# A change to a kernel

A Trainium2 kernel in Tile. Each change is traced through the code before it is run; then its result is given, and at the end why.

## The inputs

From the reference program:

~~~python
kernel_name = 'mk_adj_preln_d2_adj_512_32636e'
def setup_inputs(seed: int = 0):
    np.random.seed(seed)
    _w = jnp.asarray
    def _rec_inputs():
        import jax
        import jax.numpy as jnp
        _gk = jax.random.key(seed)
        x = 7.22e-05 + 1 * jax.random.normal(jax.random.fold_in(_gk, 1), (64, 256, 512), jnp.float32)
        _w = (1.0 + jnp.arange(256, dtype=jnp.float32)) ** -0.5
        _w = _w / _w.mean()
        _pij = jnp.clip(0.015625 * _w[:, None] * _w[None, :], 0.0, 1.0)
        _a = jax.random.uniform(jax.random.fold_in(_gk, 2), (256, 256)) < _pij
        _a = jnp.logical_or(_a, jnp.eye(256, dtype=bool))
        adj = _a.astype(jnp.int32)
        return x, adj
    x, adj = _rec_inputs()
    def _L0_gnn_setup():
        import jax, jax.numpy as jnp
        import numpy as np
        B, N, D = (8, 2048, 512)
        NEG_SLOPE = 0.2
        key = jax.random.key(seed)
        k1, k2, k3, k4, k5 = jax.random.split(key, 5)
        x = jax.random.normal(k1, (B, N, D), dtype=jnp.float32)
        adj = jax.random.randint(k2, (N, N), 0, 2, dtype=jnp.int32)
        adj = jnp.maximum(adj, jnp.eye(N, dtype=jnp.int32))
        W = jax.random.normal(k3, (D, D), dtype=jnp.float32) * (1.0 / np.sqrt(D))
        a_src = jax.random.normal(k4, (D,), dtype=jnp.float32) * (1.0 / np.sqrt(D))
        a_dst = jax.random.normal(k5, (D,), dtype=jnp.float32) * (1.0 / np.sqrt(D))
        return {'x': x, 'adj': adj, 'W': W, 'a_src': a_src, 'a_dst': a_dst}
    _L0_gnn_all = _L0_gnn_setup()
    _L0_gnn_in = {k: v for k, v in _L0_gnn_all.items() if k in ('W', 'a_src', 'a_dst', )}
    del _L0_gnn_all
    def _L1_gnn_setup():
        import jax, jax.numpy as jnp
        import numpy as np
        D_MODEL = 512
        NUM_HEADS = 8
        D_HEAD = D_MODEL // NUM_HEADS
        B, N = (4, 2048)
        key = jax.random.key(seed)
        ks = jax.random.split(key, 10)
        s = 1.0 / np.sqrt(D_MODEL)
        inp = {'h': jax.random.normal(ks[0], (B, N, D_MODEL), dtype=jnp.float32), 'adj': jax.random.randint(ks[1], (N, N), 0, 2, dtype=jnp.int32), 'Wq': jax.random.uniform(ks[2], (D_MODEL, D_MODEL), jnp.float32, -s, s), 'bq': jax.random.uniform(ks[3], (D_MODEL,), jnp.float32, -s, s), 'Wk': jax.random.uniform(ks[4], (D_MODEL, D_MODEL), jnp.float32, -s, s), 'bk': jax.random.uniform(ks[5], (D_MODEL,), jnp.float32, -s, s), 'Wv': jax.random.uniform(ks[6], (D_MODEL, D_MODEL), jnp.float32, -s, s), 'bv': jax.random.uniform(ks[7], (D_MODEL,), jnp.float32, -s, s), 'Wo': jax.random.uniform(ks[8], (D_MODEL, D_MODEL), jnp.float32, -s, s), 'bo': jax.random.uniform(ks[9], (D_MODEL,), jnp.float32, -s, s)}
        return inp
    _L1_gnn_all = _L1_gnn_setup()
    _L1_gnn_in = {k: v for k, v in _L1_gnn_all.items() if k in ('Wq', 'bq', 'Wk', 'bk', 'Wv', 'bv', 'Wo', 'bo', )}
    del _L1_gnn_all
    return {
        "x": x,
        "adj": adj,
        "L0_gnn_W": _L0_gnn_in["W"],
        "L0_gnn_a_src": _L0_gnn_in["a_src"],
        "L0_gnn_a_dst": _L0_gnn_in["a_dst"],
        "L1_gnn_Wq": _L1_gnn_in["Wq"],
        "L1_gnn_bq": _L1_gnn_in["bq"],
        "L1_gnn_Wk": _L1_gnn_in["Wk"],
        "L1_gnn_bk": _L1_gnn_in["bk"],
        "L1_gnn_Wv": _L1_gnn_in["Wv"],
        "L1_gnn_bv": _L1_gnn_in["bv"],
        "L1_gnn_Wo": _L1_gnn_in["Wo"],
        "L1_gnn_bo": _L1_gnn_in["bo"],
    }
~~~

## The kernel

This version passes the check below. Parts that the changes do not touch are left out, as marked.

~~~python
from contextlib import ExitStack
from functools import partial
import concourse.bass as bass
import concourse.tile as tile
from concourse import mybir
from concourse.masks import make_identity
from concourse._compat import with_exitstack
F32 = mybir.dt.float32
I32 = mybir.dt.int32
AF = mybir.ActivationFunctionType
ALU = mybir.AluOpType
AX = mybir.AxisListType
PSUM = bass.MemoryType.PSUM
P = 128
HEADS = 8
NEG_SLOPE = 0.2
EPS = 1e-5
MASKED = -3.0e38
FLOOR = -1.0e30
GB = 1
Q = 32
END = object()
# ... lines 23 to 40 left out
):
    nc = tc.nc
    B, N, D = x.shape
    NC = N // P
    DC = D // P
    NT = GB * NC
    TOK = NT * P
    G = B // GB
    DH = D // HEADS
    HD = D // 2
    SCALE = 1.0 / DH**0.5
    assert D == 512 and N == 256 and B % GB == 0 and DH == 64
    const = ctx.enter_context(tc.tile_pool(name="const", bufs=1))
    dram = ctx.enter_context(tc.tile_pool(name="dram", bufs=1, space=bass.MemoryType.DRAM))
    x_rows = x.rearrange("b n d -> (b n) d")
    out_rows = out.rearrange("b n d -> (b n) d")
    def load_row(src, name):
        t = const.tile([P, D], F32, tag=name, name=name)
        nc.gpsimd.dma_start(t, bass.AP(tensor=src.tensor, offset=src.offset, ap=[[0, P], [1, D]]))
        return t
    def load_col(src, name):
        t = const.tile([P, DC], F32, tag=name, name=name)
        nc.gpsimd.dma_start(t, src.rearrange("(c p) -> p c", p=P))
        return t
    ident = const.tile([P, P], F32, tag="ident", name="ident")
    make_identity(nc, ident)
    ones = const.tile([P, P], F32, tag="ones", name="ones")
    nc.gpsimd.memset(ones, 1.0)
    half = const.tile([P, 2, Q], F32, tag="half", name="half")
# ... lines 70 to 72 left out
    minus_half = const.tile([P, NT], F32, tag="minus_half", name="minus_half")
    nc.gpsimd.memset(minus_half, -0.5)
    bv_c = load_col(bv, "bv_c")
    bq_c = load_col(bq, "bq_c")
    bk_c = load_col(bk, "bk_c")
    bo_b = load_row(bo, "bo_b")
    def norm_stats(xt, nm, small):
        mv = small.tile([P, NT, 2], F32, tag="mv", name=f"mv{nm}")
        for t in range(NT):
            st = small.tile([P, 6], F32, tag="st", name=f"st{nm}_{t}")
            nc.vector.bn_stats(st, xt[:, t, :])
            nc.vector.bn_aggr(mv[:, t, :], st)
        ve = small.tile([P, NT], F32, tag="ve", name=f"ve{nm}")
        nc.vector.tensor_scalar_add(ve, mv[:, :, 1], EPS)
        rstd = small.tile([P, NT], F32, tag="rstd", name=f"rstd{nm}")
        nc.gpsimd.tensor_tensor(rstd, ve, minus_half, op=ALU.pow)
        return mv, rstd
    def project_rows(dst, hT, w_t, t):
        for c in range(DC):
            nc.tensor.matmul(
                dst, hT[:, c, t * P : (t + 1) * P], w_t[:, c, :], start=(c == 0), stop=(c == DC - 1)
            )
    def project_T(dst, hT, w_t, e):
        for c in range(DC):
            nc.tensor.matmul(
                dst, w_t[:, c, e * P : (e + 1) * P], hT[:, c, :], start=(c == 0), stop=(c == DC - 1)
            )
    flag = const.tile([1, 1], I32, tag="flag", name="flag")
    def bounded():
        weights = ctx_b.enter_context(tc.tile_pool(name="weights", bufs=1))
        big = ctx_b.enter_context(tc.tile_pool(name="big", bufs=1))
        work = ctx_b.enter_context(tc.tile_pool(name="work", bufs=1))
        small = ctx_b.enter_context(tc.tile_pool(name="small", bufs=3))
        ps_mm = ctx_b.enter_context(tc.tile_pool(name="ps_mm", bufs=6, space=PSUM))
        ps_sc = ctx_b.enter_context(tc.tile_pool(name="ps_sc", bufs=2, space=PSUM))
        def bank(shape, name):
            return ps_mm.tile(shape, F32, tag="mm", name=name)
        B11, B21, B22, T1, T2, T3, T4N = range(7)
        def load_w(src, name):
            t = weights.tile([P, DC, D], F32, tag=name, name=name)
            nc.sync.dma_start(t, src.rearrange("(c p) e -> p c e", p=P))
            return t
        def load_quarters(src, name):
            wt = weights.tile([P, 7, DC // 2, HD], F32, tag=name, name=name)
            for slot, i, j in ((B11, 0, 0), (B21, 1, 0), (B22, 1, 1), (T3, 0, 1)):
                nc.sync.dma_start(wt[:, slot, :, :], quarter_of(src, i, j))
            return wt
        def quarter_of(src, i, j):
            return src[i * HD : (i + 1) * HD, j * HD : (j + 1) * HD].rearrange(
                "(c p) e -> p c e", p=P
            )
        def combine_w(wt):
            nc.vector.tensor_sub(wt[:, T1], wt[:, T3], wt[:, B11])
            nc.vector.tensor_sub(wt[:, T2], wt[:, B22], wt[:, T1])
            nc.vector.tensor_sub(wt[:, T3], wt[:, B22], wt[:, T3])
            nc.vector.tensor_sub(wt[:, T4N], wt[:, B21], wt[:, T2])
        def combine(a, name):
            s = work.tile([P, 4, DC // 2, P], F32, tag=name[0], name="_".join(name))
            nc.vector.tensor_add(s[:, 0], a(1, 0), a(1, 1))
            nc.vector.tensor_sub(s[:, 1], s[:, 0], a(0, 0))
            nc.vector.tensor_sub(s[:, 2], a(0, 0), a(1, 0))
            nc.vector.tensor_sub(s[:, 3], a(0, 1), s[:, 1])
            return s
        def products(a, s, name, product, read):
            plan = (
                (a(0, 0), B11),
                (s[:, 1], T2),
                (a(0, 1), B21),
                (s[:, 2], T3),
                (s[:, 0], T1),
                (a(1, 1), T4N),
                (s[:, 3], B22),
            )
            for n, (left, slot) in enumerate(plan):
                ps = bank([P, D], f"{name}_{n}")
                product(ps, left, slot)
                read(n, ps)
                yield
        def add_up(n, ps, dst, s2):
            if n == 1:
                nc.vector.tensor_add(s2, dst(0, 0), ps)
            elif n == 2:
                nc.vector.tensor_add(dst(0, 0), dst(0, 0), ps)
            elif n == 3:
                nc.vector.tensor_add(dst(1, 0), s2, ps)
            elif n == 4:
                nc.vector.tensor_add(dst(1, 1), dst(1, 0), ps)
                nc.vector.tensor_add(dst(0, 1), s2, ps)
            elif n == 5:
                nc.vector.tensor_add(dst(1, 0), dst(1, 0), ps)
            elif n == 6:
                nc.vector.tensor_add(dst(0, 1), dst(0, 1), ps)
        def product_rows(wt, dst, left, slot):
            for c in range(2):
                nc.tensor.matmul(
                    dst[:, 0:HD], left[:, c, :], wt[:, slot, c, :], start=c == 0, stop=c == 1
                )
        def product_cols(wts, dst, left, slot):
            for n, wt in enumerate(wts):
                for e in range(2):
                    at = (2 * n + e) * P
                    for c in range(2):
                        nc.tensor.matmul(
                            dst[:, at : at + P], wt[:, slot, c, e * P : (e + 1) * P], left[:, c, :],
                            start=c == 0, stop=c == 1,
                        )
        xts = {}
        def load_group(g):
            xt = big.tile([P, NT, D], F32, tag="x", name=f"x_{g}", bufs=6)
            nc.sync.dma_start(
                xt, x_rows[g * TOK : (g + 1) * TOK, :].rearrange("(t p) d -> p t d", p=P)
            )
            xts[g] = xt
        w_sb = load_w(w, "w_sb")
        load_group(0)
        bias0 = weights.tile([P, 4], F32, tag="bias0", name="bias0")
        bias10 = weights.tile([P, 4], F32, tag="bias10", name="bias10")
# ... lines 190 to 194 left out
        adj_sb = work.tile([P, NC, N], I32, tag="e1", name="adj_sb", bufs=2)
        nc.gpsimd.dma_start(adj_sb, adj.rearrange("(c p) m -> p c m", p=P))
        wT = [big.tile([P, 2, D], F32, tag="h", name=f"wT_{i}", bufs=2) for i in range(2)]
# ... lines 198 to 205 left out
        for nm, col in (("src", a_src_c), ("dst", a_dst_c)):
# ... lines 207 to 215 left out
            wa[nm] = weights.tile([P, D], F32, tag=f"wa_{nm}", name=f"wa_{nm}")
            nc.vector.tensor_copy(wa[nm], pa)
        adj_f = work.tile([P, NC, N], F32, tag="em", name="adj_f", bufs=2)
        nc.vector.tensor_scalar(adj_f, adj_sb, 0.0, None, op0=ALU.not_equal)
        maskT = weights.tile([P, NC, N], F32, tag="maskT", name="maskT")
        pm = bank([P, NC, N], "pmask")
# ... lines 222 to 233 left out
        def constants():
            def whole(wt, src, nm):
                b12 = work.tile([P, DC // 2, HD], F32, tag="b12", name=f"b12_{nm}", bufs=2)
                nc.gpsimd.dma_start(b12, quarter_of(src, 0, 1))
                return ((wt[:, B11], b12), (wt[:, B21], wt[:, B22]))
# ... lines 239 to 249 left out
            ok = weights.tile([P, 2 * DC + 5], F32, tag="ok", name="ok")
            diag = weights.tile([P, P], F32, tag="diag", name="diag")
# ... lines 252 to 254 left out
            rows = weights.tile([P, 2 * DC], F32, tag="rows", name="rows")
            for j in range(2 * DC):
# ... lines 257 to 263 left out
                gm = work.tile([P, P], F32, tag="gram", name=f"gram_{j}", bufs=2)
# ... lines 265 to 268 left out
                gm = work.tile([P, P], F32, tag="gram", name=f"gram2_{j}", bufs=2)
# ... lines 270 to 273 left out
                ab = work.tile([P, P], F32, tag="gabs", name=f"gabs_{j}")
# ... lines 275 to 277 left out
            junk = work.tile([P, D], F32, tag="junk", name="junk_b")
            sq = weights.tile([P, 4], F32, tag="sq", name="sq")
            nc.vector.memset(sq, 0.0)
            for j, nm in enumerate(("src", "dst")):
                nc.vector.scalar_tensor_tensor(
                    junk, wa[nm], 1.0, wa[nm], op0=ALU.mult, op1=ALU.mult, accum_out=sq[:, j : j + 1]
                )
            for j, src in enumerate((bq, bk)):
                row = work.tile([1, D], F32, tag="b12", name=f"brow_{j}", bufs=2)
# ... lines 287 to 290 left out
                )
            nc.vector.tensor_scalar(ok[:, 2 * DC : 2 * DC + 2], sq[:, 0:2], 1.95, None, op0=ALU.is_le)
            nc.vector.tensor_scalar(ok[:, 2 * DC + 2 : 2 * DC + 4], sq[:, 2:4], 1.0, None, op0=ALU.is_le)
            yield
            big_v = weights.tile([P, 1], F32, tag="big_v", name="big_v")
            wv_q = whole(wv_sb, wvT, "v")
            svs = weights.tile([P, 2 * DC], F32, tag="svs", name="svs")
            for c in range(DC):
                for j in range(2):
                    sqv = work.tile([P, HD], F32, tag="junk", name=f"sqv_{c}_{j}")
# ... lines 301 to 304 left out
                    )
                yield
            nc.vector.tensor_reduce(big_v, svs, AX.X, ALU.add)
            nc.vector.tensor_scalar(
                ok[:, 2 * DC + 4 : 2 * DC + 5], big_v, 1.0e8, None, op0=ALU.is_le
            )
            okm = weights.tile([P, 1], F32, tag="okm", name="okm")
            nc.vector.tensor_reduce(okm, ok, AX.X, ALU.min)
            yield
            pk = bank([1, 1], "pok")
            nc.tensor.matmul(pk, okm, ones[:, 0:1], start=True, stop=True)
            nc.vector.tensor_scalar(flag, pk, P - 0.5, None, op0=ALU.is_lt)
        nodes, edges, sums0, lefts, norms, qkv, outs = {}, {}, {}, {}, {}, {}, {}
        def normalize0(g):
            xt = xts[g]
            mv, rstd = norm_stats(xt, f"0_{g}", small)
            nmr = small.tile([P, NT], F32, tag="nmr", name=f"nmr_{g}")
            nc.vector.scalar_tensor_tensor(
                nmr, mv[:, :, 0], -1.0, rstd, op0=ALU.mult, op1=ALU.mult
            )
            h = big.tile([P, NT, D], F32, tag="h", name=f"h_{g}", bufs=2)
            es = small.tile([P, NT], F32, tag="es", name=f"es_{g}")
            ed = small.tile([P, NT], F32, tag="ed", name=f"ed_{g}")
            for t in range(NT):
                nc.scalar.activation(
                    h[:, t, :], xt[:, t, :], AF.Relu, bias=nmr[:, t : t + 1], scale=rstd[:, t : t + 1]
                )
                for dst, a in ((es, "src"), (ed, "dst")):
                    junk = work.tile([P, D], F32, tag="junk", name=f"junk_{g}_{t}")
                    nc.vector.scalar_tensor_tensor(
                        junk, h[:, t, :], 1.0, wa[a], op0=ALU.mult, op1=ALU.mult,
                        accum_out=dst[:, t : t + 1],
                    )
            edl = small.tile([P, NT], F32, tag="edl", name=f"edl_{g}")
            nc.vector.tensor_scalar_mul(edl, ed, NEG_SLOPE)
            nodes[g] = h, es, ed, edl
            yield
        def weights0(g):
            h, es, ed, edl = nodes[g]
            pe = bank([P, TOK], f"pe_{g}")
            for t in range(NT):
                nc.tensor.transpose(
                    pe[:, t * P : (t + 1) * P], es[:, t : t + 1].to_broadcast([P, P]), ident
                )
            e1 = work.tile([P, NC, N], F32, tag="e1", name=f"e1_{g}", bufs=2)
            e2 = work.tile([P, NC, N], F32, tag="e2", name=f"e2_{g}")
            for m in range(NC):
                nc.scalar.activation(e1[:, m, :], pe, AF.Exp, bias=ed[:, m : m + 1])
                nc.scalar.activation(
                    e2[:, m, :], pe, AF.Exp, bias=edl[:, m : m + 1], scale=NEG_SLOPE
                )
            nc.vector.tensor_max(e1, e1, e2)
            em = work.tile([P, NC, N], F32, tag="em", name=f"em_{g}", bufs=2)
            nc.vector.tensor_mul(em, e1, maskT)
            esum = work.tile([P, N], F32, tag="esum", name=f"esum_{g}")
            nc.vector.tensor_add(esum, em[:, 0, :], em[:, 1, :])
            edges[g] = em, esum
            yield
        def aggregate0(g):
            h = nodes.pop(g)[0]
            em, esum = edges.pop(g)
            uT = big.tile([P, DC, TOK], F32, tag="uT", name=f"uT_{g}")
            for dp in range(0, DC, 2):
                pu = bank([P, 2, N], f"pu_{g}_{dp}")
                for d in range(2):
                    for m in range(NC):
                        nc.tensor.matmul(
                            pu[:, d, :],
                            h[:, m, (dp + d) * P : (dp + d + 1) * P],
                            em[:, m, :],
                            start=(m == 0),
                            stop=(m == NC - 1),
                        )
                nc.scalar.copy(uT[:, dp : dp + 2, :], pu)
                if dp == 0:
                    yield
            rs = small.tile([P, NT], F32, tag="rs", name=f"rs_{g}")
            ps = bank([P, NT], f"ps_{g}")
            for t in range(NT):
                nc.tensor.matmul(
                    ps[:, t : t + 1], esum[:, t * P : (t + 1) * P], ones[:, 0:1], start=True, stop=True
                )
            nc.vector.tensor_scalar_max(rs, ps, 1e-38)
            nc.vector.reciprocal(rs, rs)
            sums0[g] = uT, rs
            yield
        def project_half(dst, left, w_t, t, n):
            for c in (2 * n, 2 * n + 1):
                nc.tensor.matmul(
                    dst, left(c, t), w_t[:, c, :], start=(c == 0), stop=(c == DC - 1)
                )
        def transform0(g):
            xt = xts[g]
            uT, rs = sums0.pop(g)
            def left(c, t):
                return uT[:, c, t * P : (t + 1) * P]
            for t in range(NT):
                po = bank([P, D], f"po0_{g}_{t}")
                project_half(po, left, w_sb, t, 0)
                yield
                project_half(po, left, w_sb, t, 1)
                nc.vector.scalar_tensor_tensor(
                    xt[:, t, :], po, rs[:, t : t + 1], xt[:, t, :], op0=ALU.mult, op1=ALU.add
                )
                yield
        def normalize1(g):
            xt = xts[g]
            mv, rstd = norm_stats(xt, f"1_{g}", small)
            nmr = small.tile([P, NT], F32, tag="nmr1", name=f"nmr1_{g}")
            nc.vector.scalar_tensor_tensor(
                nmr, mv[:, :, 0], -1.0, rstd, op0=ALU.mult, op1=ALU.mult
            )
            norms[g] = big.tile([P, NT, D], F32, tag="xn", name=f"xn_{g}")
            for t in range(NT):
                nc.scalar.activation(
                    norms[g][:, t, :], xt[:, t, :], AF.Identity,
                    bias=nmr[:, t : t + 1], scale=rstd[:, t : t + 1],
                )
                nc.gpsimd.tensor_tensor(xt[:, t, :], xt[:, t, :], bo_b, op=ALU.add)
            yield
        def transpose1(g):
            xn = norms.pop(g)
            hT = big.tile([P, DC, TOK], F32, tag="hT", name=f"hT_{g}")
            def a(t, j):
                return hT[:, 2 * j : 2 * j + 2, t * P : (t + 1) * P]
            for t in range(NT):
                pt = bank([P, DC, P], f"pt_{g}_{t}")
                for c in range(DC):
                    nc.tensor.transpose(pt[:, c, :], xn[:, t, c * P : (c + 1) * P], ident)
                nc.scalar.activation(hT[:, :, t * P : (t + 1) * P], pt, AF.Relu)
                if t == NT - 1:
                    lefts[g] = a, combine(a, ("hs", str(g)))
                yield
        def project_qk(g):
            a, s = lefts[g]
            halves = [
                big.tile([P, 4, TOK], F32, tag=f"qk{j}", name=f"qk{j}_{g}", bufs=1 + j)
                for j in range(2)
            ]
            s2 = work.tile([P, 4, P], F32, tag="s2", name=f"s2_{g}")
            def dst(i, j):
                return halves[j][:, :, i * P : (i + 1) * P]
            def read(n, ps):
                ps = ps.rearrange("p (c n) -> p c n", c=4)
                if n == 0:
                    for c in range(4):
                        nc.scalar.activation(
                            dst(0, 0)[:, c, :], ps[:, c, :], AF.Identity, bias=bias0[:, c : c + 1]
                        )
                elif n == 4:
                    p5 = work.tile([P, 4, P], F32, tag="p5", name=f"p5_{g}")
                    for c in range(4):
                        nc.scalar.activation(
                            p5[:, c, :], ps[:, c, :], AF.Identity, bias=bias10[:, c : c + 1]
                        )
                    ps = p5
                add_up(n, ps, dst, s2)
            qkv[g] = [halves, None]
            yield from products(a, s, f"pqk_{g}", partial(product_cols, (wq_sb, wk_sb)), read)
        def project_v(g):
            a, s = lefts.pop(g)
            v = [big.tile([P, NT, HD], F32, tag=f"v{j}", name=f"v{j}_{g}") for j in range(2)]
            s2 = work.tile([P, HD], F32, tag="s2v", name=f"s2v_{g}")
            qkv[g][1] = v
            def dst(i, j):
                return v[j][:, i, :]
            def read(n, ps):
                if n == 0:
                    nc.scalar.copy(dst(0, 0), ps[:, 0:HD])
                add_up(n, ps[:, 0:HD], dst, s2)
            yield from products(a, s, f"pv_{g}", partial(product_rows, wv_sb), read)
        def attention(g):
            halves, v = qkv.pop(g)
            probs = {}
            aT = {}
            def scores(e):
                ex = work.tile([P, 2, NC, N], F32, tag="ex", name=f"ex_{g}_{e}", bufs=3)
                qk = halves[e // 2]
                psc = [ps_sc.tile([P, NC, N], F32, tag="sc", name=f"psc_{g}_{e}_{r}") for r in range(2)]
                for m in range(NC):
                    for r in range(2):
                        rows = slice(r * DH, (r + 1) * DH)
                        nc.tensor.matmul(
                            psc[r][:, m, :],
                            qk[rows, 2 + e % 2, m * P : (m + 1) * P],
                            qk[rows, e % 2, :],
                            start=True,
                            stop=True,
                        )
                for r in range(2):
                    nc.scalar.activation(ex[:, r, :, :], psc[r], AF.Exp, scale=SCALE)
                for r in range(2):
                    nc.vector.tensor_mul(ex[:, r, :, :], ex[:, r, :, :], maskT)
                sm = work.tile([P, 2, N], F32, tag="sm", name=f"sm_{g}_{e}", bufs=4)
                nc.vector.tensor_add(sm, ex[:, :, 0, :], ex[:, :, 1, :])
                probs[e] = ex, sm
            def values(e):
                pm = probs[e][0]
                pav = bank([P, N], f"pav_{g}_{e}")
                for m in range(NC):
                    for r in range(2):
                        at = (e % 2) * P + r * DH
                        nc.tensor.matmul(
                            pav[r * DH : (r + 1) * DH, :],
                            v[e // 2][:, m, at : at + DH],
                            pm[:, r, m, :],
                            start=(m == 0),
                            stop=(m == NC - 1),
                        )
                j = e // 2
                if e % 2 == 0:
                    aT[j] = work.tile([P, 2, N], F32, tag=f"aT{j}", name=f"aT{j}_{g}", bufs=2)
                nc.scalar.copy(aT[j][:, e % 2, :], pav)
            for e in range(DC):
                scores(e)
                if e:
                    values(e - 1)
                yield
            values(DC - 1)
            psm = bank([P, N], f"psm_{g}")
            for r in range(2):
                for e in range(DC):
                    nc.tensor.matmul(
                        psm[e * Q : (e + 1) * Q, :],
                        half[:, r, :],
                        probs[e][1][:, r, :],
                        start=(r == 0),
                        stop=(r == 1),
                    )
            rc = work.tile([P, N], F32, tag="rc", name=f"rc_{g}")
            nc.vector.reciprocal(rc, psm)
            rb = work.tile([P, DC, N], F32, tag="rb", name=f"rb_{g}")
            for e in range(DC):
                for r in range(2):
                    src = rc[e * Q + r * (Q // 2) : e * Q + r * (Q // 2) + 1, :]
                    nc.sync.dma_start(
                        rb[r * DH : (r + 1) * DH, e, :],
                        bass.AP(
                            tensor=src.tensor, offset=src.offset, ap=[src.ap[0], [0, DH], [1, N]]
                        ),
                    )
            outs[g] = aT, rb
            yield
        def scale(g):
            aT, rb = outs.pop(g)
            for j in range(2):
                nc.vector.tensor_mul(aT[j], aT[j], rb[:, 2 * j : 2 * j + 2, :])
            outs[g] = aT
            yield
        def output(g):
            xt = xts.pop(g)
            aT = outs.pop(g)
            def left(c, t):
                return aT[c // 2][:, c % 2, t * P : (t + 1) * P]
            for t in range(NT):
                po = bank([P, D], f"po1_{g}_{t}")
                project_half(po, left, wo_sb, t, 0)
                yield
                project_half(po, left, wo_sb, t, 1)
                nc.vector.tensor_add(xt[:, t, :], po, xt[:, t, :])
                row = (g * NT + t) * P
                nc.sync.dma_start(out_rows[row : row + P, :], xt[:, t, :])
                yield
        def load(g):
            if g:
                load_group(g)
            yield
        K, V, A, O, U = (project_qk, 0), (project_v, 0), (transform0, 1), (output, -2), (attention, -1)
        period = [
            (load, 3), (normalize0, 2),
            K, O, K, O, U, K, O, K, O, K, A, U, K, A, (weights0, 2), K, A, V, A, U,
            V, V, (normalize1, 1), (attention, 0), V, V, (aggregate0, 2), V, V, (scale, -1),
            (transpose1, 1), (aggregate0, 2), (transpose1, 1), (attention, 0),
        ]
        running = {}
        side = constants()
        for i in range(-3, G + 3):
            for n, (stage, ahead) in enumerate(period):
# ... lines 583 to 587 left out
                next(running[stage, g])
                if i > -2 and side is not None:
                    if next(side, END) is END:
                        side = None
        assert side is None
        for gen in running.values():
            assert next(gen, END) is END
    def general():
        big = ctx_g.enter_context(tc.tile_pool(name="gbig", bufs=1))
        work = ctx_g.enter_context(tc.tile_pool(name="gwork", bufs=2))
        small = ctx_g.enter_context(tc.tile_pool(name="gsmall", bufs=2))
        ps_mm = ctx_g.enter_context(tc.tile_pool(name="gps_mm", bufs=2, space=PSUM))
        ps_tr = ctx_g.enter_context(tc.tile_pool(name="gps_tr", bufs=2, space=PSUM))
        ps_sc = ctx_g.enter_context(tc.tile_pool(name="gps_sc", bufs=2, space=PSUM))
        whole = {}
        for nm, src in (("w", w), ("wq", wqT), ("wk", wkT), ("wv", wvT), ("wo", woT)):
            whole[nm] = big.tile([P, DC, D], F32, tag=f"g{nm}", name=f"g{nm}")
            nc.sync.dma_start(whole[nm], src.rearrange("(c p) e -> p c e", p=P))
        adj_sb = big.tile([P, NC, N], I32, tag="gadj", name="gadj")
        nc.gpsimd.dma_start(adj_sb, adj.rearrange("(c p) m -> p c m", p=P))
        bqs_c = big.tile([P, DC], F32, tag="gbqs", name="gbqs")
        nc.vector.tensor_scalar_mul(bqs_c, bq_c, SCALE)
        a_src_b = big.tile([P, D], F32, tag="a_src_b", name="a_src_b")
        a_dst_b = big.tile([P, D], F32, tag="a_dst_b", name="a_dst_b")
        for t, src in ((a_src_b, a_src), (a_dst_b, a_dst)):
            nc.gpsimd.dma_start(
                t, bass.AP(tensor=src.tensor, offset=src.offset, ap=[[0, P], [1, D]])
            )
        mbias = big.tile([P, NC, N], F32, tag="mbias", name="mbias")
        nc.vector.tensor_scalar(mbias, adj_sb, 0.0, MASKED, op0=ALU.is_equal, op1=ALU.mult)
        def normed_T(xt, nm):
            mv, rstd = norm_stats(xt, nm, small)
            hT = big.tile([P, DC, TOK], F32, tag="ghT", name=f"ghT{nm}")
            for t in range(NT):
                xn = work.tile([P, D], F32, tag="gxn", name=f"gxn{nm}_{t}")
# ... lines 623 to 626 left out
                pt = ps_tr.tile([P, DC, P], F32, tag="gtr", name=f"gpt{nm}_{t}")
# ... lines 628 to 631 left out
        def numerators(z, nm, floor):
            nmx = small.tile([P, 1], F32, tag="gnmx", name=f"gnmx{nm}")
            nc.vector.tensor_reduce(nmx, z, AX.X, ALU.max)
            nc.vector.tensor_scalar(nmx, nmx, FLOOR, -1.0, op0=ALU.max, op1=ALU.mult)
            pr = work.tile([P, N], F32, tag="gpr", name=f"gpr{nm}")
            sm = small.tile([P, 1], F32, tag="gsm", name=f"gsm{nm}")
# ... lines 638 to 640 left out
            rc = small.tile([P, 1], F32, tag="grc", name=f"grc{nm}")
            nc.vector.reciprocal(rc, sm)
            pp = ps_tr.tile([P, NC, P], F32, tag="gtr", name=f"gpp{nm}")
            for m in range(NC):
                nc.tensor.transpose(pp[:, m, :], pr[:, m * P : (m + 1) * P], ident)
            pT = work.tile([P, NC, P], F32, tag="gpT", name=f"gpT{nm}")
            nc.vector.tensor_copy(pT, pp)
            return pT, rc
        with tc.For_i(0, G * TOK, TOK) as at:
            xt = big.tile([P, NT, D], F32, tag="gx", name="gx")
# ... lines 651 to 654 left out
            wh = big.tile([P, NT, D], F32, tag="gwh", name="gwh")
            es = small.tile([P, NT], F32, tag="ges", name="ges")
            ed = small.tile([P, NT], F32, tag="ged", name="ged")
            for t in range(NT):
                pw = ps_mm.tile([P, D], F32, tag="gmm", name=f"gpw_{t}")
                project_rows(pw, hT, whole["w"], t)
                nc.scalar.copy(wh[:, t, :], pw)
                for dst, a in ((ed, a_dst_b), (es, a_src_b)):
                    junk = work.tile([P, D], F32, tag="gjunk", name=f"gjunk_{t}")
# ... lines 664 to 667 left out
            for b in range(GB):
                per = ps_tr.tile([P, N], F32, tag="gtr", name=f"gper_{b}")
# ... lines 670 to 674 left out
                for c in range(NC):
                    t = b * NC + c
                    z = work.tile([P, N], F32, tag="gz", name=f"gz_{t}")
# ... lines 678 to 682 left out
                    po = ps_mm.tile([P, D], F32, tag="gmm", name=f"gpo0_{t}")
# ... lines 684 to 691 left out
            qT = big.tile([P, DC, TOK], F32, tag="gqT", name="gqT")
            kT = big.tile([P, DC, TOK], F32, tag="gkT", name="gkT")
            v = big.tile([P, NT, D], F32, tag="gv", name="gv")
            for e in range(DC):
                pq = ps_mm.tile([P, TOK], F32, tag="gmm", name=f"gpq_{e}")
# ... lines 697 to 700 left out
                pk = ps_mm.tile([P, TOK], F32, tag="gmm", name=f"gpk_{e}")
                project_T(pk, hT, whole["wk"], e)
                nc.vector.tensor_scalar_add(kT[:, e, :], pk, bk_c[:, e : e + 1])
            for t in range(NT):
                pv = ps_mm.tile([P, D], F32, tag="gmm", name=f"gpv_{t}")
                project_rows(pv, hT, whole["wv"], t)
                nc.scalar.copy(v[:, t, :], pv)
            for t in range(NT):
                b, c = divmod(t, NC)
                nc.vector.tensor_add(xt[:, t, :], xt[:, t, :], bo_b)
                av = work.tile([P, D], F32, tag="gav", name=f"gav_{t}")
                for h in range(HEADS):
                    e, r = divmod(h, 2)
                    rows = slice(r * DH, (r + 1) * DH)
                    psc = ps_sc.tile([P, N], F32, tag="gsc", name=f"gpsc_{t}_{h}")
                    nc.tensor.matmul(
                        psc,
                        qT[rows, e, t * P : (t + 1) * P],
                        kT[rows, e, b * N : (b + 1) * N],
# ... lines 720 to 722 left out
                    z = work.tile([P, N], F32, tag="gz", name=f"gz1_{t}_{h}")
                    nc.vector.tensor_add(z, psc, mbias[:, c, :])
                    pT, rc = numerators(z, f"1_{t}_{h}", None)
                    pav = ps_sc.tile([P, DH], F32, tag="gav", name=f"gpav_{t}_{h}")
                    for m in range(NC):
                        nc.tensor.matmul(
                            pav,
                            pT[:, m, :],
                            v[:, b * NC + m, h * DH : (h + 1) * DH],
                            start=(m == 0),
                            stop=(m == NC - 1),
                        )
                    nc.vector.tensor_scalar_mul(av[:, h * DH : (h + 1) * DH], pav, rc)
                pa = ps_tr.tile([P, DC, P], F32, tag="gtr", name=f"gpa_{t}")
                for c in range(DC):
                    nc.tensor.transpose(pa[:, c, :], av[:, c * P : (c + 1) * P], ident)
                aT = work.tile([P, DC, P], F32, tag="gaT", name=f"gaT_{t}")
                nc.scalar.copy(aT, pa)
                po = ps_mm.tile([P, D], F32, tag="gmm", name=f"gpo1_{t}")
                project_rows(po, aT, whole["wo"], 0)
                nc.vector.tensor_add(xt[:, t, :], po, xt[:, t, :])
            nc.sync.dma_start(
                out_rows[bass.ds(at, TOK), :].rearrange("(t p) d -> p t d", p=P), xt
            )
    with ExitStack() as ctx_b:
        with tc.manual_schedule(engines={mybir.EngineType.PE}):
            bounded()
    flag_dram = dram.tile([1, 1], I32, tag="flag_dram", name="flag_dram")
    nc.sync.dma_start(flag_dram, flag)
    unproven = nc.values_load(flag_dram[0:1, 0:1], min_val=0, max_val=1)
    with tc.If(unproven > 0):
        with ExitStack() as ctx_g:
            general()
_INS = [
# ... lines 757 to 759 left out
_TRANSPOSED = {"L1_gnn_Wq", "L1_gnn_Wk", "L1_gnn_Wv", "L1_gnn_Wo"}
def kernel(**inputs):
    import numpy as _np
    import concourse.bacc as _bacc
    import concourse.tile as _tile
    from concourse import mybir as _mybir
    from concourse.bass_utils import run_bass_kernel_spmd as _run
    nc = _bacc.Bacc("TRN2", target_bir_lowering=False, num_devices=1)
    arrays, args = {}, []
    for name in _INS:
# ... lines 770 to 772 left out
        args.append(nc.dram_tensor(f"in_{name}_dram", a.shape, _mybir.dt.from_np(a.dtype), kind="ExternalInput").ap())
    shape = _np.asarray(inputs["x"]).shape
    args.append(nc.dram_tensor("out_0_dram", shape, _mybir.dt.float32, kind="ExternalOutput").ap())
    with _tile.TileContext(nc) as tc:
        kernel_body(tc, *args)
    r = _run(nc, [arrays], core_ids=[0])
    return r.results[0]["out_0_dram"]
~~~

## The check

Each version is built for the chip and then run in the instruction-level simulator with its race detector on. The run must end, and the outputs must be finite and agree with the reference within bounds. A version can fail by a data race, a semaphore race, a deadlock, NaN or inf, wrong values, a read of memory that it has not written, or a refusal by the build. The simulator fills memory that was never written with NaN and refuses most reads of bytes that still belong to an earlier tile. Tile gives a tile its slot at its first write; tiles of one tag take their slots in the order in which the code first writes them, while other ready work may be reordered; a deadlock over slots is found when the kernel is built.

## Change 1, to the kernel above

~~~diff
--- before.py
+++ after.py
@@ -76,17 +76,21 @@
     bq_c = load_col(bq, "bq_c")
     bk_c = load_col(bk, "bk_c")
     bo_b = load_row(bo, "bo_b")
-    def norm_stats(xt, nm, small):
-        mv = small.tile([P, NT, 2], F32, tag="mv", name=f"mv{nm}")
-        for t in range(NT):
-            st = small.tile([P, 6], F32, tag="st", name=f"st{nm}_{t}")
-            nc.vector.bn_stats(st, xt[:, t, :])
-            nc.vector.bn_aggr(mv[:, t, :], st)
+    def token_stats(mv, x_t, nm, small):
+        st = small.tile([P, 6], F32, tag="st", name=f"st{nm}")
+        nc.vector.bn_stats(st, x_t)
+        nc.vector.bn_aggr(mv, st)
+    def inverse_std(mv, nm, small):
         ve = small.tile([P, NT], F32, tag="ve", name=f"ve{nm}")
         nc.vector.tensor_scalar_add(ve, mv[:, :, 1], EPS)
         rstd = small.tile([P, NT], F32, tag="rstd", name=f"rstd{nm}")
         nc.gpsimd.tensor_tensor(rstd, ve, minus_half, op=ALU.pow)
-        return mv, rstd
+        return rstd
+    def norm_stats(xt, nm, small):
+        mv = small.tile([P, NT, 2], F32, tag="mv", name=f"mv{nm}")
+        for t in range(NT):
+            token_stats(mv[:, t, :], xt[:, t, :], f"{nm}_{t}", small)
+        return mv, inverse_std(mv, nm, small)
     def project_rows(dst, hT, w_t, t):
         for c in range(DC):
             nc.tensor.matmul(
@@ -103,8 +107,7 @@
         big = ctx_b.enter_context(tc.tile_pool(name="big", bufs=1))
         work = ctx_b.enter_context(tc.tile_pool(name="work", bufs=1))
         small = ctx_b.enter_context(tc.tile_pool(name="small", bufs=3))
-        ps_mm = ctx_b.enter_context(tc.tile_pool(name="ps_mm", bufs=6, space=PSUM))
-        ps_sc = ctx_b.enter_context(tc.tile_pool(name="ps_sc", bufs=2, space=PSUM))
+        ps_mm = ctx_b.enter_context(tc.tile_pool(name="ps_mm", bufs=8, space=PSUM))
         def bank(shape, name):
             return ps_mm.tile(shape, F32, tag="mm", name=name)
         B11, B21, B22, T1, T2, T3, T4N = range(7)
@@ -314,11 +317,12 @@
             pk = bank([1, 1], "pok")
             nc.tensor.matmul(pk, okm, ones[:, 0:1], start=True, stop=True)
             nc.vector.tensor_scalar(flag, pk, P - 0.5, None, op0=ALU.is_lt)
-        nodes, edges, sums0, lefts, norms, qkv, outs = {}, {}, {}, {}, {}, {}, {}
+        nodes, edges, sums0, lefts, norms, qkv, vs, outs = {}, {}, {}, {}, {}, {}, {}, {}
         def normalize0(g):
             xt = xts[g]
             mv, rstd = norm_stats(xt, f"0_{g}", small)
             nmr = small.tile([P, NT], F32, tag="nmr", name=f"nmr_{g}")
+            yield
             nc.vector.scalar_tensor_tensor(
                 nmr, mv[:, :, 0], -1.0, rstd, op0=ALU.mult, op1=ALU.mult
             )
@@ -329,6 +333,8 @@
                 nc.scalar.activation(
                     h[:, t, :], xt[:, t, :], AF.Relu, bias=nmr[:, t : t + 1], scale=rstd[:, t : t + 1]
                 )
+            yield
+            for t in range(NT):
                 for dst, a in ((es, "src"), (ed, "dst")):
                     junk = work.tile([P, D], F32, tag="junk", name=f"junk_{g}_{t}")
                     nc.vector.scalar_tensor_tensor(
@@ -353,6 +359,7 @@
                 nc.scalar.activation(
                     e2[:, m, :], pe, AF.Exp, bias=edl[:, m : m + 1], scale=NEG_SLOPE
                 )
+            yield
             nc.vector.tensor_max(e1, e1, e2)
             em = work.tile([P, NC, N], F32, tag="em", name=f"em_{g}", bufs=2)
             nc.vector.tensor_mul(em, e1, maskT)
@@ -376,14 +383,14 @@
                             stop=(m == NC - 1),
                         )
                 nc.scalar.copy(uT[:, dp : dp + 2, :], pu)
-                if dp == 0:
-                    yield
+                yield
             rs = small.tile([P, NT], F32, tag="rs", name=f"rs_{g}")
             ps = bank([P, NT], f"ps_{g}")
             for t in range(NT):
                 nc.tensor.matmul(
                     ps[:, t : t + 1], esum[:, t * P : (t + 1) * P], ones[:, 0:1], start=True, stop=True
                 )
+            yield
             nc.vector.tensor_scalar_max(rs, ps, 1e-38)
             nc.vector.reciprocal(rs, rs)
             sums0[g] = uT, rs
@@ -409,7 +416,13 @@
                 yield
         def normalize1(g):
             xt = xts[g]
-            mv, rstd = norm_stats(xt, f"1_{g}", small)
+            mv = small.tile([P, NT, 2], F32, tag="mv", name=f"mv1_{g}")
+            for t in range(NT):
+                token_stats(mv[:, t, :], xt[:, t, :], f"1_{g}_{t}", small)
+                if t == 0:
+                    yield
+            rstd = inverse_std(mv, f"1_{g}", small)
+            yield
             nmr = small.tile([P, NT], F32, tag="nmr1", name=f"nmr1_{g}")
             nc.vector.scalar_tensor_tensor(
                 nmr, mv[:, :, 0], -1.0, rstd, op0=ALU.mult, op1=ALU.mult
@@ -432,13 +445,13 @@
                 for c in range(DC):
                     nc.tensor.transpose(pt[:, c, :], xn[:, t, c * P : (c + 1) * P], ident)
                 nc.scalar.activation(hT[:, :, t * P : (t + 1) * P], pt, AF.Relu)
-                if t == NT - 1:
-                    lefts[g] = a, combine(a, ("hs", str(g)))
-                yield
+                yield
+            lefts[g] = a, combine(a, ("hs", str(g)))
+            yield
         def project_qk(g):
             a, s = lefts[g]
             halves = [
-                big.tile([P, 4, TOK], F32, tag=f"qk{j}", name=f"qk{j}_{g}", bufs=1 + j)
+                big.tile([P, 4, TOK], F32, tag=f"qk{j}", name=f"qk{j}_{g}")
                 for j in range(2)
             ]
             s2 = work.tile([P, 4, P], F32, tag="s2", name=f"s2_{g}")
@@ -459,13 +472,13 @@
                         )
                     ps = p5
                 add_up(n, ps, dst, s2)
-            qkv[g] = [halves, None]
+            qkv[g] = halves
             yield from products(a, s, f"pqk_{g}", partial(product_cols, (wq_sb, wk_sb)), read)
         def project_v(g):
             a, s = lefts.pop(g)
             v = [big.tile([P, NT, HD], F32, tag=f"v{j}", name=f"v{j}_{g}") for j in range(2)]
             s2 = work.tile([P, HD], F32, tag="s2v", name=f"s2v_{g}")
-            qkv[g][1] = v
+            vs[g] = v
             def dst(i, j):
                 return v[j][:, i, :]
             def read(n, ps):
@@ -474,13 +487,13 @@
                 add_up(n, ps[:, 0:HD], dst, s2)
             yield from products(a, s, f"pv_{g}", partial(product_rows, wv_sb), read)
         def attention(g):
-            halves, v = qkv.pop(g)
-            probs = {}
-            aT = {}
+            halves = qkv[g]
+            aT = []
+            sums = []
             def scores(e):
-                ex = work.tile([P, 2, NC, N], F32, tag="ex", name=f"ex_{g}_{e}", bufs=3)
+                ex = work.tile([P, 2, NC, N], F32, tag="ex", name=f"ex_{g}_{e}", bufs=2)
                 qk = halves[e // 2]
-                psc = [ps_sc.tile([P, NC, N], F32, tag="sc", name=f"psc_{g}_{e}_{r}") for r in range(2)]
+                psc = [bank([P, NC, N], f"psc_{g}_{e}_{r}") for r in range(2)]
                 for m in range(NC):
                     for r in range(2):
                         rows = slice(r * DH, (r + 1) * DH)
@@ -493,41 +506,45 @@
                         )
                 for r in range(2):
                     nc.scalar.activation(ex[:, r, :, :], psc[r], AF.Exp, scale=SCALE)
+                return ex
+            def masks(e, ex):
                 for r in range(2):
                     nc.vector.tensor_mul(ex[:, r, :, :], ex[:, r, :, :], maskT)
                 sm = work.tile([P, 2, N], F32, tag="sm", name=f"sm_{g}_{e}", bufs=4)
                 nc.vector.tensor_add(sm, ex[:, :, 0, :], ex[:, :, 1, :])
-                probs[e] = ex, sm
-            def values(e):
-                pm = probs[e][0]
-                pav = bank([P, N], f"pav_{g}_{e}")
-                for m in range(NC):
-                    for r in range(2):
-                        at = (e % 2) * P + r * DH
-                        nc.tensor.matmul(
-                            pav[r * DH : (r + 1) * DH, :],
-                            v[e // 2][:, m, at : at + DH],
-                            pm[:, r, m, :],
-                            start=(m == 0),
-                            stop=(m == NC - 1),
-                        )
-                j = e // 2
-                if e % 2 == 0:
-                    aT[j] = work.tile([P, 2, N], F32, tag=f"aT{j}", name=f"aT{j}_{g}", bufs=2)
-                nc.scalar.copy(aT[j][:, e % 2, :], pav)
-            for e in range(DC):
-                scores(e)
-                if e:
-                    values(e - 1)
-                yield
-            values(DC - 1)
+                return sm
+            def values(j, pair):
+                v = vs[g]
+                pav = bank([P, 2, N], f"pav_{g}_{j}")
+                for i in range(2):
+                    for m in range(NC):
+                        for r in range(2):
+                            at = i * P + r * DH
+                            nc.tensor.matmul(
+                                pav[r * DH : (r + 1) * DH, i, :],
+                                v[j][:, m, at : at + DH],
+                                pair[i][:, r, m, :],
+                                start=(m == 0),
+                                stop=(m == NC - 1),
+                            )
+                aT.append(work.tile([P, 2, N], F32, tag=f"aT{j}", name=f"aT{j}_{g}", bufs=2 - j))
+                nc.scalar.copy(aT[j], pav)
+            for j in range(2):
+                pair = [scores(2 * j + i) for i in range(2)]
+                yield
+                for i in range(2):
+                    sums.append(masks(2 * j + i, pair[i]))
+                    yield
+                values(j, pair)
+                if j == 0:
+                    yield
             psm = bank([P, N], f"psm_{g}")
             for r in range(2):
                 for e in range(DC):
                     nc.tensor.matmul(
                         psm[e * Q : (e + 1) * Q, :],
                         half[:, r, :],
-                        probs[e][1][:, r, :],
+                        sums[e][:, r, :],
                         start=(r == 0),
                         stop=(r == 1),
                     )
@@ -569,12 +586,15 @@
             if g:
                 load_group(g)
             yield
-        K, V, A, O, U = (project_qk, 0), (project_v, 0), (transform0, 1), (output, -2), (attention, -1)
+        K, V, W, O = (project_qk, 0), (project_v, 0), (transform0, 1), (output, -2)
+        N0, E0, U0, N1, X1 = (
+            (normalize0, 2), (weights0, 2), (aggregate0, 2), (normalize1, 1), (transpose1, 1)
+        )
+        A, A_OLD = (attention, 0), (attention, -1)
         period = [
-            (load, 3), (normalize0, 2),
-            K, O, K, O, U, K, O, K, O, K, A, U, K, A, (weights0, 2), K, A, V, A, U,
-            V, V, (normalize1, 1), (attention, 0), V, V, (aggregate0, 2), V, V, (scale, -1),
-            (transpose1, 1), (aggregate0, 2), (transpose1, 1), (attention, 0),
+            (load, 3), A_OLD, K, A_OLD, O, K, O, K, N0, O, K, O, N0, K, W, K, W, N1, K, N0, W, W, N1,
+            A_OLD, A, N1, A, V, A, V, E0, V, V, E0, V, U0, V, (scale, -1), V, X1, U0, X1, U0, X1, U0,
+            A, A,
         ]
         running = {}
         side = constants()
@@ -745,7 +765,11 @@
                 out_rows[bass.ds(at, TOK), :].rearrange("(t p) d -> p t d", p=P), xt
             )
     with ExitStack() as ctx_b:
-        with tc.manual_schedule(engines={mybir.EngineType.PE}):
+        engines = {
+            mybir.EngineType.PE, mybir.EngineType.DVE, mybir.EngineType.Activation,
+            mybir.EngineType.SP,
+        }
+        with tc.manual_schedule(engines=engines):
             bounded()
     flag_dram = dram.tile([1, 1], I32, tag="flag_dram", name="flag_dram")
     nc.sync.dma_start(flag_dram, flag)
~~~

### Trace

1. The diff, hunk by hunk.
 - `norm_stats` is split into `token_stats` and `inverse_std`; tags `st`, `mv`, `ve` and `rstd` stay.
 - PSUM pools go from 6+2 banks to one tag `mm` with 8.
 - Dict `vs` is added.
 - `normalize0`, `weights0`, `aggregate0`, `normalize1` and `transpose1` get more yields.
 - `qk1` goes from 2 buffers to 1, `ex` from 3 to 2, `aT1` from 2 to 1.
 - `attention` is rewritten as two pairs, with `pav` a whole bank `[P, 2, N]`.
 - `period` is rewritten.
 - `manual_schedule` now also fixes the order of DVE, Activation and SP.

2. Does each stage meet exactly as many entries as it has yields? `assert next(gen, END) is END` depends on it.
 - `attention`: per j, one yield after `scores` and two after `masks`, plus one for `j == 0` and the final one: 3+1+3+1 = 8. The period has A_OLD three times and A five times: 8.
 - `project_qk`: 7 products, 7 K. `project_v`: 7 and 7.
 - `transform0`: 4 yields, 4 W. `output`: 4 and 4.
 - `normalize0`: 3 yields, N0 three times. `normalize1`: one at `t == 0`, one after `inverse_std`, one final, so 3; N1 three times.
 - `weights0`: 2 and 2. `aggregate0`: two inside the `dp` loop, one after the `ps` matmuls, one final, so 4; U0 four times.
 - `transpose1`: 2+1 = 3, X1 three times. `load` and `scale`: 1 each.
 All agree. The lines that compute g and create generators (583 to 587) are left out; the printed `next(running[stage, g])` shows that A and A_OLD share one generator per g.

3. Is every name set before it is read? Attention trips for g: A trips 1, 2, 3 in iteration g, around the first V entries; trips 4 and 5 at the end of the period; trips 6, 7, 8 in iteration g+1.
 - Trip 1 reads `qkv[g]`, set at K1 of the same iteration, with K7 earlier too.
 - `v = vs[g]` is first evaluated at trip 4, after V7.
 - `outs[g]` is set at trip 8; `scale` follows in that iteration, and `output` starts one iteration later.
 - `lefts[g]` comes from X1 in iteration g-1; K and V read it in iteration g.
 - `sums0[g]` comes from U0 in iteration g-2, W reads it in g-1.
 - `edges[g]` is set at the second E0, before the first U0.
 - N1's first trip reads `xt[:, 0, :]` after the second W, which wrote t=0. Its second trip reads t=1 after the fourth W.
 Each producer has been emitted by then, so Tile records the dependency.

4. With four engines in program order, a slot deadlock needs a tile first written before, or by, the last instruction that accesses the tile whose slot it takes. How do the one-buffer tags fare?
 - `qk0`: rewritten at K1 of g+1. Its last read is trip 1. `qk1` is read at trip 5, `pair = [scores(2 * j + i) ...]` with j=1, at the end of iteration g. Both precede K1.
 - `v0` is last read at trip 4 and `v1` at trip 8. V1 of g+1 comes after `A_OLD, A, N1, A`, hence after trip 8.
 - `aT1` of g is written at trip 8 in iteration g+1 and last read by the fourth O of iteration g+2. `aT1` of g+1 is written at the third A_OLD of g+2, and the fourth O is earlier. The order holds.
 - `hT` is last read at V6 and `hs` at V7; X1 follows.
 - `xn` of g+1 is written at the third N1, after X1 of the previous iteration read the old one.
 - `uT`: W reads the old one, U0 comes later in the period.
 - `rb` and `rc`: written at trip 8, read by `scale` in the same iteration (`rc` by its DMAs).
 - `esum` and `e2`: written in E0, spent by U0 or by the second E0.

5. Tags with more buffers.
 - `ex`, 2: trip 1 takes both, `values(0, pair)` at trip 4 is the last reader, and trip 5 takes them again. Trip 8 frees them before trip 1 of g+1, since the period has `A_OLD, A`.
 - `sm`, 4: e0 and e1 in trips 2 and 3, e2 and e3 in trips 6 and 7, all read by `psm` in trip 8. The next `masks` is trip 2 of g+1, after that.
 - `aT0`, 2: g+2's is written at trip 4 late in iteration g+2, after O of g finished.
 - `x`, 6: at `load` of iteration i the live tiles are i-2 to i+2, which is five; the new one makes six. The tile of i-3 ended with its out DMAs in iteration i-1. `load` on SP stands behind those DMAs and needs nothing later.
 - `h`, 2, and `e1`, `em`, 2: one iteration of life each.
 - `mv`, 3, is shared by N0 and N1. `mv0` is dead after N0's second trip, which precedes N1's first; at most one is live.

6. Can eight banks under one tag run out? Tiles open across a yield are `po1` (O to O, one K between), `po0` (W to W) and `ps` (third to fourth U0, an X1 between). The others are written and read within one trip. `scores` opens two and emits both Exps before the next pair. At most about three of eight are live. Whether `constants` holds a bank across a yield lies partly in left-out lines. Eight banks of 2 KiB fill PSUM exactly as 6+2 did, and `general` opens its pools after `ctx_b` closes.

7. Does `start` in the widened `pav` destroy a sum? For i=0, m=0, r=0 the clear covers the bank on partitions 0-63; r=1 clears 64-127. Those are separate quadrants, so interleaving r is harmless, by the Trainium skill's page on PSUM (zero region = bank × quadrants written). m=1 adds to its own set bits. At i=1 the clear removes i=0's bits but not its data, and i=0 had already received m=1. The `for i` loop outside `for m` closes this. 512 fp32 are one bank.

8. `scores` uses row tiles 0-63 and 64-127. The same page warns against two row tiles writing one bank. `psc[0]` and `psc[1]` are separate live tiles, so separate banks. Reuse of such a bank by another `mm` tile waits for the Exp that read it, and that Exp waited for the matmuls.

9. Values: `pair[i][:, r, m, :]` with `v[j][:, m, i*P + r*DH ...]` matches the old `e = 2j+i`. `nc.scalar.copy(aT[j], pav)` writes both halves, `[P, 2, N]` each. `sums[e]` is appended in order e = 0..3. `aT` is a list of two, indexed by `c // 2` later. `v[1]` columns are complete after V7.

10. Pool stays freely scheduled. `rstd` is written by Pool from `ve` and read one trip later. The Pool add into `xt` comes after both stats reads and after the Identity activation of that t; `output` reads `xt` later. All are tile accesses in emission order, so Tile puts the waits in. No Pool work here has to precede something that waits on it in reverse.

11. The side generator runs after each entry that runs from i = -1, and over the whole loop there are far more of those than its trips, so `assert side is None` holds. Its `b12`, `gram` and `junk` order is unchanged within itself. `junk` is otherwise used by `normalize0` only inside one trip; `sqv` is written in left-out lines. SBUF use falls (`qk1`, `ex` and `aT1` lose a buffer each), so space cannot fail.

12. Weighing: no fault was found. The riskiest new access is the single `aT1` buffer, written at the third A_OLD while `output` of the previous group must already be through. It is closed by `O, N0, K, W` standing before `A_OLD, A, N1` in `period`. What remains is a slot cycle among left-out lines under four fixed engine orders. The forecast is that the version passes.

Verdict before the run: it passes the check (chance of passing: 83 in 100).

### Result

The version passed the check.

## Why change 1 passed

A near version failed with a data race:

~~~text
PsumBankConflict: PSUM bank conflict (core 0): PE WRITE(psc_0_0_0_680) and the earlier PE WRITE(psc_0_0_0_680) both use PSUM bank 3, partitions 0-31, and nothing orders them: the earlier instruction is PE instruction #186 and engine PE is only synchronized with PE instructions through #172. PSUM collision: two Tensor Engine matmuls from different row tiles (stationary operands at SBUF partitions 0 and 64, tiling mode 64x128) write the same PSUM bank quadrant (partitions 0-127 and 0-127) without ordering. The PE array runs different row tiles of one tiling mode concurrently; on trn2 this is NRT error 1004 (PSUM_COLLISION) at 4 or more fp32 columns per matmul and silently wrong sums at 1-2 col [cut]
~~~

From that version to this one (the hunks that bear on the fault; 2 others are left out):

~~~diff
--- before.py
+++ after.py
@@ -492,12 +492,12 @@
             sums = []
             def scores(e):
-                ex = work.tile([P, NC, 2, N], F32, tag="ex", name=f"ex_{g}_{e}", bufs=2)
+                ex = work.tile([P, 2, NC, N], F32, tag="ex", name=f"ex_{g}_{e}", bufs=2)
                 qk = halves[e // 2]
-                psc = [bank([P, 2, N], f"psc_{g}_{e}_{m}") for m in range(NC)]
+                psc = [bank([P, NC, N], f"psc_{g}_{e}_{r}") for r in range(2)]
                 for m in range(NC):
                     for r in range(2):
                         rows = slice(r * DH, (r + 1) * DH)
                         nc.tensor.matmul(
-                            psc[m][:, r, :],
+                            psc[r][:, m, :],
                             qk[rows, 2 + e % 2, m * P : (m + 1) * P],
                             qk[rows, e % 2, :],
~~~

The easiest place to break is `scores(e)`. Its matmuls contract only 64 rows, `rows = slice(r * DH, (r + 1) * DH)`, so r=0 and r=1 are different row tiles issued back to back with no wait between them. `psc = [bank([P, NC, N], f"psc_{g}_{e}_{r}") for r in range(2)]` together with `psc[r][:, m, :]` gives each row tile its own bank. The two m writes inside one bank come from one row tile.

The near version used `psc[m][:, r, :]`. The first two matmuls of its `scores(0)` wrote psc_0_0_0 from stationary operands at partitions 0 and 64. The message names exactly that pair: two PE writes of bank 3, mode 64x128, unordered. Disjoint columns do not help. The skill's PSUM page and the message both state that row tiles of one tiling mode must not share a bank quadrant unordered. The tile dependency does not help either, since two Tensor Engine instructions get queue order only.

The move of `psc` from its own two-bank pool into `mm` keeps this property, because two live tiles hold separate banks and reuse waits for the Exp that read the old tile. The fixed orders of PE, DVE, Activation and SP also close: each one-buffer tag is rewritten after its last reader, for instance `aT1` at the third A_OLD, after the fourth O.

On a chip. No chip run of this version is shown, and a pass in the simulator leaves that open.

The trace in hindsight. The forecast was right. Step 8 decided the place where the near version failed: separate live tiles, hence separate banks, for rows 0-63 and 64-127. Steps 2 to 5 carry the rest; recounted, the period holds 8 attention entries, 7 K, 7 V, 4 W, 4 O, 4 U0 and 3 each of N0, N1 and X1, matching the yields. Step 12 ranked the single `aT1` buffer as the riskiest access, where the near run points at `psc`. Step 11 rested on left-out lines for the trips of `constants`, and step 2 for how g and the generators are formed. The pass settles for this build the doubt about a slot cycle in left-out lines.

To carry over. When score tiles move to another PSUM pool or are regrouped, check that matmuls of one tiling mode whose operands start at different row-tile partitions (here 0 and 64) do not write the same bank quadrant unordered, since disjoint columns of one bank are not enough.
